# A change to a kernel

A Trainium2 kernel in Tile for eight cores. Each change is traced through the code before it is run; then its result is given, and at the end why.

## The inputs

From the reference program:

~~~python
kernel_name = 'mk_xattn_ffn_d1_seqx_r4_92d52c'
~~~

The reference program's inputs, by name, type and shape, before any split over the cores:

~~~text
x: bfloat16 [16, 256, 512]
ctx_2048: bfloat16 [16, 256, 512]
L0_ffn_W1: bfloat16 [2048, 512]
L0_ffn_W2: bfloat16 [512, 2048]
~~~

## The kernel

This version passes the check below.

~~~python
import numpy as np
from contextlib import ExitStack
import concourse.bass as bass
from concourse import mybir
from concourse.masks import make_identity
F32 = mybir.dt.float32
BF16 = mybir.dt.bfloat16
I16 = mybir.dt.int16
I32 = mybir.dt.int32
ALU = mybir.AluOpType
ACT = mybir.ActivationFunctionType
AX = mybir.AxisListType
P = 128
GROUPS = [list(range(8))]
ALL = ("core_a", "core_b", "hbm")
PSUM = bass.MemoryType.PSUM
def input_shard_spec():
    return {
        "x": (ALL, None, None),
        "ctx_2048": (ALL, None, None),
        "L0_ffn_W1": (ALL, None),
        "L0_ffn_W2": (None, ALL),
    }
LIMIT = 60.0
SEND = (mybir.EngineType.Pool,)
class Plan:
    HOP, SAME = 0.2, 0.13
    def __init__(self, slots):
        self.ops, self.slots = {}, slots
    def add(self, name, eng, dur, deps, fn, alloc=None, frees=(), bias=0.0):
        assert name not in self.ops, name
        self.ops[name] = dict(
            name=name, eng=eng, dur=dur, deps=list(deps), fn=fn, alloc=alloc, frees=list(frees), bias=bias
        )
    def run(self):
        ops = self.ops
        users = {n: [] for n in ops}
        for n, o in ops.items():
            for d in o["deps"]:
                users[d].append(n)
        freers = {}
        for n, o in ops.items():
            for a in o["frees"]:
                freers.setdefault(a, []).append(n)
        tail = {}
        def height(n):
            if n not in tail:
                o = ops[n]
                tail[n] = o["dur"] + o["bias"] + max([height(u) + self.HOP for u in users[n]], default=0.0)
            return tail[n]
        for n in ops:
            height(n)
        engine, end = {"ACT": 2.95, "Pool": 2.1}, {}
        rings = {tag: [] for tag in self.slots}
        todo = set(ops)
        while todo:
            best = None
            cands = []
            for n in todo:
                o = ops[n]
                if any(d not in end for d in o["deps"]):
                    continue
                engs = o["eng"] if isinstance(o["eng"], tuple) else (o["eng"],)
                start = max(engine.get(e, 0.0) for e in engs)
                for d in o["deps"]:
                    same = ops[d]["eng"] == o["eng"]
                    lag = 0.0 if (same and o["eng"] == "PE") else self.SAME if same else self.HOP
                    start = max(start, end[d] + lag)
                if o["alloc"]:
                    ring, k = rings[o["alloc"]], self.slots[o["alloc"]]
                    if len(ring) >= k:
                        fs = freers[ring[-k]]
                        if any(f not in end for f in fs):
                            continue
                        start = max(start, max(end[f] for f in fs) + 0.15)
                cands.append((start, n, engs))
            assert cands, sorted(todo)[:20]
            first = min(c[0] for c in cands)
            near = [c for c in cands if c[0] <= first + 0.35]
            start, n, engs = max(near, key=lambda c: (tail[c[1]] - 25.0 * (c[0] - first), c[1]))
            o = ops[n]
            o["fn"]()
            end[n] = start + o["dur"]
            o["start"] = start
            for e in engs:
                engine[e] = end[n]
            if o["alloc"]:
                rings[o["alloc"]].append(n)
            todo.remove(n)
        return end
class Kernel:
    def __init__(self, tc, ins, outs, es):
        self.tc, self.nc = tc, tc.nc
        self.x, self.ctx, self.w1, self.w2 = ins["x"], ins["ctx_2048"], ins["L0_ffn_W1"], ins["L0_ffn_W2"]
        self.out = outs[0]
        pool = lambda name, bufs, **kw: es.enter_context(tc.tile_pool(name=name, bufs=bufs, **kw))
        self.const = pool("const", 1)
        self.work = pool("work", 2)
        self.small = pool("small", 4)
        self.ps = {tag: pool("ps_" + tag, 2, space=PSUM) for tag in "saf"}
        self.v = {}
    def c(self, name, shape, dt):
        t = self.const.tile(shape, dt, name=name)
        self.v[name] = t
        return t
    def w(self, name, shape, dt, tag):
        t = self.work.tile(shape, dt, tag=tag, name=name)
        self.v[name] = t
        return t
    def s(self, name, n=1, dt=F32):
        t = self.const.tile([P, n], dt, name=name)
        self.v[name] = t
        return t
    def p(self, name, shape, dt, tag):
        t = self.ps[tag].tile(shape, dt, tag=tag, name=name)
        self.v[name] = t
        return t
    def send(self, dst, src, key, pattern="R p f -> S p R f"):
        recv = self.cc.sems[self.sent]
        self.sent += 1
        inc = self.cc.remote_dma_broadcast_einops(dst, src, remote_sem=recv, repeat=pattern)
        self.cc.wait_inc(recv, inc, acquire=[dst])
    def load(self):
        nc, c = self.nc, self.c
        xr = self.x[:, :, :].rearrange("b (u p) m -> p (b u) m", p=P)
        cr = self.ctx[:, :, :].rearrange("b (u p) m -> p (b u) m", p=P)
        self.xs = [c(f"x{t}", [P, 512], BF16)[:] for t in range(4)]
        self.call = c("call", [P, 4, 512], BF16)
        self.cs = [self.call[:, t] for t in range(4)]
        w1t, w2t = c("w1t", [P, 2, 512], BF16), c("w2t", [P, 4, 256], BF16)
        nc.sync.dma_start(out=self.xs[0], in_=xr[:, 0])
        nc.scalar.dma_start(out=w1t[:], in_=self.w1[:, :].rearrange("(j p) d -> p j d", p=P))
        nc.sync.dma_start(out=self.cs[0], in_=cr[:, 0])
        nc.scalar.dma_start(out=w2t[:], in_=self.w2[:, :].rearrange("(k p) f -> p k f", p=P))
        for t in range(1, 4):
            nc.sync.dma_start(out=self.xs[t], in_=xr[:, t])
        for t in range(1, 4):
            nc.sync.dma_start(out=self.cs[t], in_=cr[:, t])
        half = self.half = c("half", [P, 4], F32)
        nc.gpsimd.memset(half[:], -0.5)
        warm = c("warm", [P, 2], F32)
        nc.scalar.activation(warm[:, 0:1], half[:, 0:1], ACT.Exp)
        idf = c("idf", [P, P], F32)
        make_identity(nc, idf[:])
        self.idb = c("idb", [P, P], BF16)
        nc.vector.tensor_copy(self.idb[:], idf[:])
        self.ones = c("ones", [P, P], F32)
        nc.vector.memset(self.ones[:], 1.0)
        self.blk = c("blk", [P, 28], BF16)
        nc.gpsimd.memset(self.blk[:], 0.0)
        for j in range(4):
            nc.gpsimd.memset(self.blk[32 * j : 32 * j + 32, 12 + j : 13 + j], 1.0)
        self.mv = c("mv", [P, 4, 2], F32)
        self.ve = c("ve", [P, 4], F32)
        self.rs = c("rs", [P, 4], F32)
        self.qall = c("qall", [P, 4, 512], BF16)
        self.qn = [self.qall[:, t] for t in range(4)]
        self.vt = [c(f"vt{t}", [P, 4, 4, 33], BF16) for t in range(4)]
        self.xall = c("xall", [P, 4, 512], BF16)
        self.xa = [self.xall[:, t] for t in range(4)]
        self.at = [c(f"at{t}", [P, 4, P], BF16) for t in range(4)]
        self.x1 = [c(f"xx{t}", [P, 512], F32) for t in range(4)]
        self.xqt = [c(f"xqt{t}", [P, 4, P], BF16) for t in range(4)]
        self.g = 2 * [c(f"g{t}", [P, 16, P], BF16) for t in range(2)]
        self.gf = 2 * [c(f"gf{t}", [P, 16, P], BF16) for t in range(2)]
        for t in range(4):
            nc.gpsimd.memset(self.vt[t][:, :, :, 32:33], 1.0)
        self.parts = c("parts", [P, 8, 2], F32)
        self.all1 = c("all1", [P, 8, 1024], BF16)
        self.all2 = c("all2", [P, 8, 1024], BF16)
        self.yall = [c(f"yall{t}", [P, 8, 512], BF16) for t in range(4)]
        nc.vector.memset(self.xall[:], 0.0)
    def plan_norm1(self, t):
        nc, add = self.nc, self.plan.add
        def st():
            nc.vector.bn_stats(self.s(f"st{t}", 6)[:], self.xs[t])
        def ag():
            nc.vector.bn_aggr(self.mv[:, t, :], self.v[f"st{t}"][:])
        def ve():
            nc.gpsimd.tensor_scalar(self.ve[:, t : t + 1], self.mv[:, t, 1:2], 1e-5, None, ALU.add)
        def rs():
            nc.gpsimd.tensor_tensor(self.rs[:, t : t + 1], self.ve[:, t : t + 1], self.half[:, 0:1], ALU.pow)
        def ves():
            nc.gpsimd.tensor_scalar(self.ve[:, 1:4], self.mv[:, 1:4, 1], 1e-5, None, ALU.add)
        def rss():
            nc.gpsimd.tensor_tensor(self.rs[:, 1:4], self.ve[:, 1:4], self.half[:, 0:3], ALU.pow)
        def ap():
            nc.vector.tensor_scalar(
                self.qn[t], self.xs[t], self.mv[:, t, 0:1], self.rs[:, t : t + 1], ALU.subtract, ALU.mult
            )
        def vp():
            vp = self.p(f"vp{t}", [P, 512], BF16, "a")
            for c in range(4):
                nc.tensor.transpose(vp[:, c * P : (c + 1) * P], self.cs[t][:, c * P : (c + 1) * P], self.idb[:])
            self.have.add(f"vp{t}")
        def vc():
            nc.vector.tensor_copy(
                self.vt[t][:, :, :, 0:32], self.v[f"vp{t}"][:].rearrange("p (c h v) -> p c h v", c=4, h=4)
            )
            self.have.add(f"vt{t}")
        add(f"st{t}", "DVE", 0.6, [f"x{t}"] + (["ap0"] if t else []), st)
        add(f"ag{t}", "DVE", 0.08, [f"st{t}"], ag)
        if t == 0:
            add("ve0", "Pool", 0.18, ["ag0"], ve)
            add("rs0", "Pool", 0.51, ["ve0"], rs)
        if t == 3:
            add("ve", "Pool", 0.18, ["ag1", "ag2", "ag3"], ves)
            add("rs", "Pool", 0.52, ["ve"], rss)
        add(f"ap{t}", "DVE", 0.33, ["rs" if t else "rs0"], ap)
        add(f"vp{t}", "PE", 0.43, [f"c{t}"], vp, alloc="a")
        add(f"vc{t}", "DVE", 0.34, [f"vp{t}"], vc, frees=[f"vp{t}"])
        def sq(e, which, src):
            def go():
                e.tensor_tensor(self.c(f"sq{which}{t}", [P, 512], BF16)[:], src, src, ALU.mult)
            return go
        def nm(which):
            def go():
                if t == 0:
                    self.p("norm" + which, [16, 512], F32, "f")
                nc.tensor.matmul(
                    self.v["norm" + which][:],
                    self.blk[:, 12 - 4 * t : 28 - 4 * t],
                    self.v[f"sq{which}{t}"][:],
                    start=t == 0,
                    stop=t == 3,
                )
            return go
        add(f"sqq{t}", "DVE", 0.34, [f"ap{t}"], sq(nc.vector, "q", self.qn[t]))
        add(f"sqk{t}", "Pool", 1.11, [f"c{t}", "rs" if t > 1 else "rs0"], sq(nc.gpsimd, "k", self.cs[t]))
        for w in "qk":
            deps = [f"sq{w}{t}"] + ([f"nm{w}{t-1}"] if t else [f"sq{w}3"])
            add(f"nm{w}{t}", "PE", 0.43, deps, nm(w), alloc=None if t else "f")
    def plan_guard(self):
        nc, add = self.nc, self.plan.add
        def mx(i, which):
            def go():
                if "peaks" not in self.v:
                    self.c("peaks", [16, 2], F32)
                nc.vector.tensor_reduce(self.v["peaks"][:, i : i + 1], self.v["norm" + which][:], AX.X, ALU.max)
            return go
        def bad():
            prod = self.c("prod", [16, 1], F32)
            m = self.v["peaks"]
            nc.vector.tensor_tensor(prod[:], m[:, 0:1], m[:, 1:2], ALU.mult)
            self.c("bad", [16, 1], F32)
            nc.vector.tensor_scalar(self.v["bad"][:], prod[:], LIMIT * abs(LIMIT) * 32.0, None, ALU.is_gt)
        def fl():
            f = self.p("flagp", [1, 1], F32, "f")
            nc.tensor.matmul(f[:], self.v["bad"][:], self.ones[0:16, 0:1], start=True, stop=True)
        def fc():
            nc.vector.tensor_copy(self.c("flag", [1, 1], I32)[:], self.v["flagp"][:])
        def br():
            flag = self.nc.values_load(self.v["flag"][0:1, 0:1])
            with self.tc.If(flag > 0, preferred_fallthrough_block=False, name="guard"):
                self.safe_attention()
        for i, w in enumerate("qk"):
            add("peak" + w, "DVE", 0.6, [f"nm{w}3"], mx(i, w), frees=[f"nm{w}0"])
        add("bad", "DVE", 0.3, ["peakq", "peakk"], bad)
        add("flagp", "PE", 0.1, ["bad"], fl, alloc="f")
        add("flag", "DVE", 0.07, ["flagp"], fc, frees=["flagp"])
        add("branch", ("PE", "ACT", "DVE", "Pool"), 0.3, ["flag", "wc11", "wc21", "own"], br, bias=10.0)
    def safe_attention(self):
        nc, v = self.nc, self.v
        scale = float(1.0 / np.sqrt(32.0))
        def tile_body(t):
            one = bass.ds(t, 1)
            qn, ct = self.w("fqn", [P, 512], BF16, "hi"), self.w("fct", [P, 512], BF16, "lo")
            nc.vector.tensor_copy(qn[:].unsqueeze(1), self.qall[:, one, :])
            nc.vector.tensor_copy(ct[:].unsqueeze(1), self.call[:, one, :])
            vs = self.w("fvs", [P, 4, 4, 33], BF16, "fvs")
            vp = self.p("fvp", [P, 512], BF16, "f")
            for c in range(4):
                cols = slice(c * P, c * P + P)
                nc.tensor.transpose(vp[:, cols], ct[:, cols], self.idb[:])
            nc.vector.memset(vs[:, :, :, 32:33], 1.0)
            nc.vector.tensor_copy(vs[:, :, :, 0:32], vp[:].rearrange("p (c h v) -> p c h v", c=4, h=4))
            at = self.w("fat", [P, 4, P], BF16, "fat")
            with self.tc.For_i(0, 4) as mc:
                qm = self.w("fqm", [P, P], BF16, "m1")
                nc.vector.tensor_copy(qm[:], qn[:, bass.ds(mc * P, P)])
                am = self.w("fam", [P, P], BF16, "m2")
                for j in range(4):
                    rows = slice(32 * j, 32 * j + 32)
                    s = self.p(f"fs{j}", [P, 512], F32, "f")
                    nc.tensor.matmul(s[:], qm[rows, :], ct[rows, :], start=True, stop=True)
                    mx = self.small.tile([P, 1], F32, tag="fmx", name=f"fmx{j}")
                    nc.vector.tensor_reduce(mx[:], s[:], AX.X, ALU.max)
                    nc.vector.tensor_scalar(mx[:], mx[:], -scale, None, ALU.mult)
                    e = self.w(f"fe{j}", [P, 512], BF16, "fe")
                    nc.scalar.activation(e[:], s[:], ACT.Exp, bias=mx[:], scale=scale)
                    ep = self.p(f"fp{j}", [P, 512], BF16, "f")
                    for c in range(4):
                        nc.tensor.transpose(ep[:, c * P : (c + 1) * P], e[:, c * P : (c + 1) * P], self.idb[:])
                    et = self.w(f"ft{j}", [P, 512], BF16, "ft")
                    nc.vector.tensor_copy(et[:], ep[:])
                    o = self.p(f"fo{j}", [P, 33], F32, "f")
                    for c in range(4):
                        nc.tensor.matmul(o[:], et[:, c * P : (c + 1) * P], vs[:, c, j, :], start=c == 0, stop=c == 3)
                    rd = self.small.tile([P, 1], F32, tag="frd", name=f"frd{j}")
                    nc.vector.reciprocal(rd[:], o[:, 32:33])
                    nc.vector.tensor_scalar(am[:, rows], o[:, 0:32], rd[:], None, ALU.mult)
                nc.vector.tensor_copy(at[:, bass.ds(mc, 1), :], am[:].unsqueeze(1))
            xp = self.p("fx", [P, 512], BF16, "f")
            for mc in range(4):
                nc.tensor.transpose(xp[:, mc * P : (mc + 1) * P], at[:, mc, :], self.idb[:])
            nc.vector.tensor_copy(self.xall[:, one, :], xp[:].unsqueeze(1))
        with self.tc.For_i(0, 4) as t:
            tile_body(t)
        have = self.have
        for t in range(4):
            nc.vector.memset(self.cs[t], 0.0)
            if f"vt{t}" in have:
                nc.vector.memset(self.vt[t][:, :, :, 0:32], 0.0)
            elif f"vp{t}" in have:
                nc.vector.memset(v[f"vp{t}"][:], 0.0)
            for pr in range(2):
                if f"at{t}{pr}" in have:
                    nc.vector.memset(self.at[t][:, :, pr * 64 : pr * 64 + 64], 0.0)
                elif f"pv{t}{pr}" in have:
                    nc.vector.memset(v[f"pv{t}{pr}"][:], 0.0)
                    nc.vector.memset(v[f"pv{t}{pr}"][:, :, :, 32:33], 1.0)
                else:
                    for c in range(4):
                        if f"e{t}{pr}{c}" in have:
                            nc.vector.memset(v[f"pexp{t}{pr}"][:, c], 1.0)
                        elif f"s{t}{pr}{c}" in have:
                            nc.vector.memset(v[f"s{t}{pr}{c}"][:], 0.0)
    def plan_weights(self):
        nc, add, v = self.nc, self.plan.add, self.v
        flat = lambda w: v[f"w{w}t"][:].rearrange("p a b -> p (a b)")
        def ab(w):
            def go():
                if w == 1:
                    self.c("part", [P, 2], F32)
                nc.scalar.activation(
                    self.w(f"junk{w}", [P, 1024], BF16, "ab8")[:], flat(w), ACT.Abs, accum_out=v["part"][:, w - 1 : w]
                )
            return go
        def pw():
            nc.tensor.matmul(self.p("pw", [P, 2], F32, "f")[:], self.ones[:], v["part"][:], start=True, stop=True)
        def own():
            nc.vector.tensor_copy(self.c("own", [P, 2], F32)[:], v["pw"][:])
        def sendp():
            self.send(self.parts[:], v["own"][:], "parts")
        def tot():
            nc.vector.tensor_reduce(self.s("tot", 2)[:], self.parts[:].rearrange("p r f -> p f r"), AX.X, ALU.add)
        def mw():
            self.mw = self.s("mw", 2)
            nc.vector.tensor_scalar(self.mw[:], v["tot"][:], 1.0 / (2048 * 512), 1e-5, ALU.mult, ALU.max)
        def th():
            nc.vector.tensor_scalar(self.s("th", 2)[:], self.mw[:], 0.5, None, ALU.mult)
            nc.vector.tensor_scalar(self.s("nth", 2)[:], self.mw[:], -0.5, None, ALU.mult)
        def tp(w, h):
            def go():
                pt = self.p(f"wp{w}{h}", [P, 512], BF16, "f")
                src = flat(w)
                for i in range(4):
                    if w == 1:
                        k, j = (h * 4 + i) // 2, i % 2
                        b = src[:, j * 512 + k * P : j * 512 + k * P + P]
                    else:
                        j, k = h, i
                        b = src[:, k * 256 + j * P : k * 256 + j * P + P]
                    nc.tensor.transpose(pt[:, i * P : (i + 1) * P], b, self.idb[:])
            return go
        def cp(w, h):
            def go():
                if h == 0:
                    self.c(f"wt{w}", [P, 1024], BF16)
                nc.vector.tensor_copy(v[f"wt{w}"][:, h * 512 : h * 512 + 512], v[f"wp{w}{h}"][:])
            return go
        def hi(w):
            nc_e = nc.vector if w == 1 else nc.vector
            def go():
                nc_e.tensor_scalar(
                    self.w(f"hi{w}", [P, 1024], BF16, "hi")[:], v[f"wt{w}"][:], v["th"][:, w - 1 : w], None, ALU.is_gt
                )
            return go
        def lo(w):
            def go():
                nc.vector.tensor_scalar(
                    self.w(f"lo{w}", [P, 1024], BF16, "lo")[:], v[f"wt{w}"][:], v["nth"][:, w - 1 : w], None, ALU.is_lt
                )
            return go
        def tn(w):
            def go():
                nc.vector.tensor_tensor(self.c(f"mine{w}", [P, 1024], BF16)[:], v[f"hi{w}"][:], v[f"lo{w}"][:], ALU.subtract)
            return go
        def sw(w):
            def go():
                self.send((self.all1, self.all2)[w - 1][:], v[f"mine{w}"][:], f"all{w}")
            return go
        add("wab1", "ACT", 1.04, ["w1"], ab(1))
        add("wab2", "ACT", 1.04, ["w2", "wab1"], ab(2))
        add("pw", "PE", 0.1, ["wab1", "wab2"], pw, alloc="f")
        add("own", "DVE", 0.07, ["pw"], own, frees=["pw"])
        add("sendp", "Pool", 0.1, ["own"], sendp)
        add("parts", "DMA", 0.6, ["sendp"], lambda: None)
        add("tot", "DVE", 0.09, ["parts"], tot)
        add("mw", "DVE", 0.07, ["tot"], mw)
        add("th", "DVE", 0.14, ["mw"], th)
        for w in (1, 2):
            for h in range(2):
                add(f"wp{w}{h}", "PE", 0.43, [f"w{w}"], tp(w, h), alloc="f")
                add(f"wc{w}{h}", "DVE", 0.33, [f"wp{w}{h}"] + ([f"wc{w}0"] if h else []), cp(w, h), frees=[f"wp{w}{h}"])
            add(f"hi{w}", "DVE", 0.4, [f"wc{w}0", f"wc{w}1", "th"], hi(w))
            add(f"lo{w}", "DVE", 0.4, [f"wc{w}0", f"wc{w}1", "th"], lo(w))
            add(f"tn{w}", "DVE", 0.6, [f"hi{w}", f"lo{w}"], tn(w))
            add(f"sendw{w}", "Pool", 0.1, [f"tn{w}", "sendp" if w == 1 else "sendw1"], sw(w), bias=40.0 if w == 1 else 0.0)
            add(f"all{w}", "DMA", 6.0, [f"sendw{w}"], lambda: None)
    def plan_attention(self, t):
        nc, add, v = self.nc, self.plan.add, self.v
        def sc(pr, c):
            def go():
                s = self.p(f"s{t}{pr}{c}", [P, 2, 512], F32, "s")
                for i in range(2):
                    rows = slice(32 * (pr * 2 + i), 32 * (pr * 2 + i) + 32)
                    nc.tensor.matmul(
                        s[:, i, :],
                        self.cs[t][rows, c * P : (c + 1) * P],
                        self.qn[t][rows, :],
                        start=True,
                        stop=True,
                    )
                self.have.add(f"s{t}{pr}{c}")
            return go
        def ex(pr, c):
            def go():
                if c == 0:
                    self.w(f"pexp{t}{pr}", [P, 4, 2, 512], BF16, "pexp")
                nc.scalar.activation(
                    v[f"pexp{t}{pr}"][:, c], v[f"s{t}{pr}{c}"][:], ACT.Exp, scale=float(1.0 / np.sqrt(32.0))
                )
                self.have.add(f"e{t}{pr}{c}")
            return go
        def pv(pr):
            def go():
                pv = self.p(f"pv{t}{pr}", [P, 2, 4, 33], F32, "a")
                pexp = v[f"pexp{t}{pr}"]
                for i in range(2):
                    for mc in range(4):
                        for c in range(4):
                            nc.tensor.matmul(
                                pv[:, i, mc, :],
                                pexp[:, c, i, mc * P : (mc + 1) * P],
                                self.vt[t][:, c, pr * 2 + i, :],
                                start=c == 0,
                                stop=c == 3,
                            )
                self.have.add(f"pv{t}{pr}")
            return go
        def nr(pr):
            def go():
                pv = v[f"pv{t}{pr}"]
                rd = self.small.tile([P, 2, 4, 1], F32, tag="rd", name=f"rd{t}{pr}")
                nc.vector.reciprocal(rd[:], pv[:, :, :, 32:33])
                nc.vector.tensor_tensor(
                    self.at[t][:].rearrange("p m (i c) -> p i m c", c=32)[:, pr * 2 : pr * 2 + 2],
                    pv[:, :, :, 0:32],
                    rd[:].to_broadcast([P, 2, 4, 32]),
                    ALU.mult,
                )
                self.have.add(f"at{t}{pr}")
            return go
        for pr in range(2):
            for c in range(4):
                n = f"{t}{pr}{c}"
                add("s" + n, "PE", 0.35, [f"ap{t}", f"c{t}"] + self.last_s, sc(pr, c), alloc="s")
                add("e" + n, "ACT", 0.91, ["s" + n] + self.last_e, ex(pr, c), alloc=None if c else "pexp", frees=["s" + n])
                self.last_s, self.last_e = ["s" + n], ["e" + n]
            add(f"pv{t}{pr}", "PE", 0.95, [f"e{t}{pr}3", f"vc{t}"], pv(pr), alloc="a", frees=[f"e{t}{pr}0"])
            add(f"nr{t}{pr}", "DVE", 0.6, [f"pv{t}{pr}"], nr(pr), frees=[f"pv{t}{pr}"])
    def plan_quant1(self, t):
        nc, add, v = self.nc, self.plan.add, self.v
        def res():
            x1p, at = self.p(f"x1p{t}", [P, 512], F32, "a"), self.at[t]
            nc.tensor.matmul(x1p[:], self.idb[:], self.xs[t], start=True, stop=False, skip_group_check=True)
            nc.tensor.matmul(x1p[:], self.idb[:], self.xa[t], start=False, stop=False, skip_group_check=True)
            for mc in range(4):
                nc.tensor.matmul(
                    x1p[:, mc * P : (mc + 1) * P], at[:, mc, :], self.idb[:], start=False, stop=mc == 3, skip_group_check=True
                )
        def x1():
            nc.scalar.copy(self.x1[t][:], v[f"x1p{t}"][:])
        def st():
            nc.vector.bn_stats(self.s(f"bs{t}", 6)[:], v[f"x1p{t}"][:])
        def hi():
            nc.vector.tensor_reduce(self.s(f"hi_{t}")[:], self.x1[t][:], AX.X, ALU.max)
        def lo():
            nc.vector.tensor_reduce(self.s(f"lo_{t}")[:], self.x1[t][:], AX.X, ALU.min)
        def ag():
            nc.vector.bn_aggr(self.s(f"mv2{t}", 2)[:], v[f"bs{t}"][:])
        def ve():
            nc.gpsimd.tensor_scalar(self.s(f"ve2{t}")[:], v[f"mv2{t}"][:, 1:2], 1e-5, None, ALU.add)
        def r2():
            nc.gpsimd.tensor_tensor(self.s(f"r2{t}")[:], v[f"ve2{t}"][:], self.half[:, 0:1], ALU.pow)
        def ma():
            nc.vector.tensor_scalar(
                self.s(f"ma{t}")[:], v[f"hi_{t}"][:], v[f"mv2{t}"][:, 0:1], 1.0 / 127.0, ALU.subtract, ALU.mult
            )
        def mb():
            nc.vector.tensor_scalar(
                self.s(f"mb{t}")[:], v[f"lo_{t}"][:], v[f"mv2{t}"][:, 0:1], -1.0 / 127.0, ALU.subtract, ALU.mult
            )
        def mx():
            floor = float(1e-5 * np.sqrt(1e-5) / 127.0)
            nc.vector.tensor_scalar(self.s(f"mx{t}")[:], v[f"ma{t}"][:], v[f"mb{t}"][:], floor, ALU.max, ALU.max)
        def qs():
            nc.vector.reciprocal(self.s(f"qs{t}")[:], v[f"mx{t}"][:])
        def xi():
            nc.vector.tensor_scalar(
                self.w(f"xi{t}", [P, 512], I16, "xi")[:], self.x1[t][:], v[f"mv2{t}"][:, 0:1], v[f"qs{t}"][:], ALU.subtract, ALU.mult
            )
        def dq():
            nc.gpsimd.tensor_scalar(
                self.s(f"dq{t}")[:], v[f"mx{t}"][:], v[f"r2{t}"][:], self.mw[:, 0:1], ALU.mult, ALU.mult
            )
        def xq():
            nc.vector.tensor_scalar(self.w(f"xq{t}", [P, 512], BF16, "xq")[:], v[f"xi{t}"][:], v[f"dq{t}"][:], None, ALU.mult)
        def fl():
            pt = self.p(f"fl{t}", [P, 512], BF16, "a")
            for k in range(4):
                nc.tensor.transpose(pt[:, k * P : (k + 1) * P], v[f"xq{t}"][:, k * P : (k + 1) * P], self.idb[:])
        def xc():
            nc.vector.tensor_copy(self.xqt[t][:], v[f"fl{t}"][:].rearrange("p (k n) -> p k n", k=4))
        add(f"res{t}", "PE", 0.8, [f"nr{t}0", f"nr{t}1", "branch"], res, alloc="a")
        add(f"x1{t}", "ACT", 0.48, [f"res{t}"], x1, frees=[f"res{t}"])
        add(f"bs{t}", "DVE", 0.6, [f"res{t}"], st, frees=[f"res{t}"])
        add(f"hi_{t}", "DVE", 0.6, [f"x1{t}"], hi)
        add(f"lo_{t}", "DVE", 0.6, [f"x1{t}"], lo)
        add(f"av{t}", "DVE", 0.08, [f"bs{t}"], ag)
        add(f"ve2{t}", "Pool", 0.18, [f"av{t}"], ve)
        add(f"r2{t}", "Pool", 0.51, [f"ve2{t}"], r2)
        add(f"ma{t}", "DVE", 0.13, [f"hi_{t}", f"av{t}"], ma)
        add(f"mb{t}", "DVE", 0.13, [f"lo_{t}", f"av{t}"], mb)
        add(f"mx{t}", "DVE", 0.13, [f"ma{t}", f"mb{t}"], mx)
        add(f"qs{t}", "DVE", 0.08, [f"mx{t}"], qs)
        add(f"xi{t}", "DVE", 0.46, [f"qs{t}"], xi, alloc="xi")
        add(f"dq{t}", "Pool", 0.32, [f"mx{t}", f"r2{t}", "mw"], dq)
        add(f"xq{t}", "DVE", 0.27, [f"xi{t}", f"dq{t}"], xq, alloc="xq", frees=[f"xi{t}"])
        add(f"fl{t}", "PE", 0.3, [f"xq{t}"], fl, alloc="a", frees=[f"xq{t}"])
        add(f"xc{t}", "DVE", 0.34, [f"fl{t}"], xc, frees=[f"fl{t}"])
    def plan_ffn(self, t):
        nc, add, v = self.nc, self.plan.add, self.v
        late = t >= 2
        n = 8 if late else 4
        parts = 16 // n
        g, gf = self.g[t], self.gf[t]
        gain = 1.0 if late else 0.5
        on_pool = (1, 3) if late else (1, 2, 3)
        def up(q):
            def go():
                z = self.p(f"z{t}{q}", [P, n, P], F32, "s" if late else "f")
                for i in range(n):
                    f = q * n + i
                    r, j = f // 2, f % 2
                    for k in range(4):
                        o = k * 256 + j * P
                        nc.tensor.matmul(z[:, i, :], self.all1[:, r, o : o + P], self.xqt[t][:, k, :], start=k == 0, stop=k == 3)
            return go
        def tanh(q):
            def go():
                nc.scalar.activation(self.w(f"th{t}{q}", [P, n, P], F32, "tanh")[:], v[f"z{t}{q}"][:], ACT.Tanh, scale=0.5)
            return go
        def gg(q):
            def go():
                nc.vector.scalar_tensor_tensor(
                    g[:, q * n : q * n + n], v[f"th{t}{q}"][:], 1.0, v[f"z{t}{q}"][:], ALU.add, ALU.mult
                )
            return go
        def silu(q):
            def go():
                nc.scalar.activation(g[:, q * n : q * n + n], v[f"z{t}{q}"][:], ACT.Silu)
            return go
        def ab(q):
            def go():
                rn = self.w(f"rn{t}{q}", [P, 4, P], BF16, f"rn{t % 2}")
                a = self.w(f"ab{t}{q}", [P, n, P], BF16, "ab8" if late else "ab4") if late or q else rn
                nc.vector.tensor_scalar(a[:].bitcast(I16), g[:, q * n : q * n + n].bitcast(I16), 0x7FFF, None, ALU.bitwise_and)
                if late:
                    b = self.w(f"af{t}{q}", [P, 4, P], BF16, "af") if q else rn
                    nc.vector.tensor_tensor(b[:], a[:, 0:4], a[:, 4:8], ALU.max)
                    a = b
                if q:
                    nc.vector.tensor_tensor(rn[:], v[f"run{t}"][:], a[:], ALU.max)
                v[f"run{t}"] = rn
            return go
        def m1():
            run = v[f"run{t}"]
            m2 = self.w(f"m2{t}", [P, 2, P], BF16, "m2")
            nc.vector.tensor_tensor(m2[:], run[:, 0:2], run[:, 2:4], ALU.max)
            nc.vector.tensor_tensor(self.w(f"m1{t}", [P, P], BF16, "m1")[:], m2[:, 0], m2[:, 1], ALU.max)
        def gp():
            nc.tensor.transpose(self.p(f"gp{t}", [P, P], BF16, "a")[:], v[f"m1{t}"][:], self.idb[:])
        def hm():
            nc.vector.tensor_reduce(self.s(f"hm{t}")[:], v[f"gp{t}"][:], AX.X, ALU.max)
        def hc():
            nc.vector.tensor_scalar(self.s(f"hc{t}")[:], v[f"hm{t}"][:], 1e-5 / gain, 1.0 / 127.0, ALU.max, ALU.mult)
        def sf():
            nc.vector.reciprocal(self.s(f"sf{t}")[:], v[f"hc{t}"][:])
        def sb():
            nc.vector.tensor_copy(self.s(f"sb{t}", 1, BF16)[:], v[f"sf{t}"][:])
        def sp():
            nc.tensor.transpose(self.p(f"sp{t}", [P, P], BF16, "a")[:], v[f"sb{t}"][:].to_broadcast([P, P]), self.idb[:])
        def rsb():
            nc.vector.reciprocal(self.s(f"rsb{t}")[:], v[f"sb{t}"][:])
        def hd():
            nc.vector.tensor_scalar(self.s(f"hd{t}")[:], v[f"rsb{t}"][:], self.mw[:, 1:2], gain, ALU.mult, ALU.mult)
        def gi(q):
            def go():
                i = self.w(f"gi{t}{q}", [P, 4, P], I16, "gi")
                nc.vector.tensor_tensor(
                    i[:], g[:, q * 4 : q * 4 + 4], v[f"sp{t}"][:].unsqueeze(1).to_broadcast([P, 4, P]), ALU.mult
                )
            return go
        def gc(q):
            def go():
                e = nc.gpsimd if q in on_pool else nc.vector
                e.tensor_copy(gf[:, q * 4 : q * 4 + 4], v[f"gi{t}{q}"][:])
            return go
        halves = 2 if t == 3 else 1
        width = 512 // halves
        def dn(h, q):
            def go():
                if q == 0:
                    self.p(f"o2{t}{h}", [P, width], F32, "f")
                for f in range(q * 4, q * 4 + 4):
                    r, j = f // 2, f % 2
                    nc.tensor.matmul(
                        v[f"o2{t}{h}"][:],
                        gf[:, f, :],
                        self.all2[:, r, j * 512 + h * width : j * 512 + h * width + width],
                        start=f == 0,
                        stop=f == 15,
                    )
            return go
        def y(h):
            def go():
                nc.vector.scalar_tensor_tensor(
                    self.c(f"y{t}{h}", [P, width], BF16)[:],
                    v[f"o2{t}{h}"][:],
                    v[f"hd{t}"][:],
                    self.x1[t][:, h * width : (h + 1) * width],
                    ALU.mult,
                    ALU.add,
                )
            return go
        def ys(h):
            def go():
                self.send(self.yall[t][:, :, h * width : (h + 1) * width], v[f"y{t}{h}"][:], f"y{t}{h}")
            return go
        def out(h):
            def go():
                o = self.out[:, :, :].rearrange("(r b) (u p) m -> p b u r m", b=2, p=P)
                cols = slice(h * width, (h + 1) * width)
                nc.sync.dma_start(out=o[:, t // 2, t % 2, :, cols], in_=self.yall[t][:, :, cols])
            return go
        for q in range(parts):
            base = ["all1", f"xc{t}"] + (["e313"] if late else [])
            add(f"z{t}{q}", "PE", 0.066 * n * 4, base, up(q), alloc="s" if late else "f")
            if late:
                add(f"g{t}{q}", "ACT", 0.92, [f"z{t}{q}", "x13"] + ([f"g{t}0"] if q else []), silu(q), alloc=None if q else f"g{t % 2}", frees=[f"z{t}{q}"])
            else:
                add(f"th{t}{q}", "ACT", 0.48, [f"z{t}{q}"], tanh(q), alloc="tanh")
                add(f"g{t}{q}", "DVE", 0.61, [f"th{t}{q}"] + ([f"g{t}0"] if q else []), gg(q), alloc=None if q else f"g{t % 2}", frees=[f"z{t}{q}", f"th{t}{q}"])
            add(f"ab{t}{q}", "DVE", 0.9 if late else 0.55, [f"g{t}{q}"] + ([f"ab{t}{q-1}"] if q else []), ab(q))
        add(f"m1{t}", "DVE", 0.4, [f"ab{t}{parts-1}"], m1)
        add(f"gp{t}", "PE", 0.1, [f"m1{t}"], gp, alloc="a")
        add(f"hm{t}", "DVE", 0.2, [f"gp{t}"], hm, frees=[f"gp{t}"])
        add(f"hc{t}", "DVE", 0.07, [f"hm{t}"], hc)
        add(f"sf{t}", "DVE", 0.08, [f"hc{t}"], sf)
        add(f"sb{t}", "DVE", 0.07, [f"sf{t}"], sb)
        add(f"sp{t}", "PE", 0.1, [f"sb{t}"], sp, alloc="a")
        add(f"rsb{t}", "DVE", 0.07, [f"sb{t}"], rsb)
        add(f"hd{t}", "DVE", 0.13, [f"rsb{t}", "mw"], hd)
        for q in range(4):
            add(f"gi{t}{q}", "DVE", 0.33, [f"sp{t}"], gi(q), alloc="gi", frees=[f"sp{t}", f"g{t}0"])
            pool = q in on_pool
            add(f"gc{t}{q}", "Pool" if pool else "DVE", 0.55 if pool else 0.2, [f"gi{t}{q}"] + ([f"gc{t}0"] if q else []), gc(q), alloc=None if q else f"gf{t % 2}", frees=[f"gi{t}{q}"])
        for h in range(halves):
            for q in range(4):
                deps = [f"gc{t}{q}", "all2"] + ([f"dn{t}{h}{q-1}"] if q else [f"dn{t}{h-1}3"] if h else [])
                add(f"dn{t}{h}{q}", "PE", 1.05 / halves, deps, dn(h, q), alloc="f" if q == 0 else None, frees=[f"gc{t}0"])
            add(f"y{t}{h}", "DVE", 0.66 / halves, [f"dn{t}{h}3", f"hd{t}"], y(h), frees=[f"dn{t}{h}0"])
            order = [f"sendw2"] if t == 0 else [f"ys{t-1}0"] if h == 0 else [f"ys{t}{h-1}"]
            if t > 0 and h == 0:
                order = [f"ys{t-1}0"]
            add(f"ys{t}{h}", "Pool", 0.1, [f"y{t}{h}"] + order, ys(h))
            add(f"yr{t}{h}", "DMA", 3.0 / halves, [f"ys{t}{h}"], lambda: None)
            add(f"out{t}{h}", "DMA", 3.1 / halves, [f"yr{t}{h}"], out(h), bias=5.0 * (3 - t))
    def run(self):
        self.load()
        self.have, self.last_s, self.last_e, self.sent = set(), [], [], 0
        self.plan = plan = Plan({"s": 2, "a": 2, "f": 2, "pexp": 2, "xi": 2, "xq": 2, "tanh": 2, "gi": 2, "g0": 1, "g1": 1, "gf0": 1, "gf1": 1})
        for i, (n, d) in enumerate(
            [("x0", 2.2), ("w1", 3.1), ("c0", 3.55), ("w2", 4.3), ("x1", 4.75), ("x2", 5.15), ("x3", 5.5), ("c1", 5.95), ("c2", 6.35), ("c3", 6.75)]
        ):
            plan.add(n, "LD" + n, d, [], lambda: None)
        for t in range(4):
            self.plan_norm1(t)
        self.plan_guard()
        self.plan_weights()
        for t in range(4):
            self.plan_attention(t)
        for t in range(4):
            self.plan_quant1(t)
            self.plan_ffn(t)
        E = mybir.EngineType
        outs = [self.parts[:], self.all1[:], self.all2[:]] + [y[:] for y in self.yall]
        with self.tc.collective(replica_groups=GROUPS, shared_outs=outs, sems=8) as self.cc:
            with self.tc.manual_schedule(engines={E.PE, E.Activation, E.DVE, E.Pool}):
                self.end = plan.run()
def kernel(tc, ins, outs):
    with ExitStack() as es:
        Kernel(tc, ins, outs, es).run()
~~~

## The check

Each version is built for the chip and then run in the instruction-level simulator with its race detector on. The run must end, and the outputs must be finite and agree with the reference within bounds. A version can fail by a data race, a semaphore race, a deadlock, NaN or inf, wrong values, a read of memory that it has not written, or a refusal by the build. The simulator fills memory that was never written with NaN and refuses most reads of bytes that still belong to an earlier tile. Tile gives a tile its slot at its first write; tiles of one tag take their slots in the order in which the code first writes them, while other ready work may be reordered; a deadlock over slots is found when the kernel is built.

## Change 1, to the kernel above

~~~diff
--- before.py
+++ after.py
@@ -485,9 +485,9 @@
         def st():
             nc.vector.bn_stats(self.s(f"bs{t}", 6)[:], v[f"x1p{t}"][:])
         def hi():
-            nc.vector.tensor_reduce(self.s(f"hi_{t}")[:], self.x1[t][:], AX.X, ALU.max)
+            nc.vector.tensor_reduce(self.s(f"hi_{t}")[:], v[f"x1p{t}"][:], AX.X, ALU.max)
         def lo():
-            nc.vector.tensor_reduce(self.s(f"lo_{t}")[:], self.x1[t][:], AX.X, ALU.min)
+            nc.vector.tensor_reduce(self.s(f"lo_{t}")[:], v[f"x1p{t}"][:], AX.X, ALU.min)
         def ag():
             nc.vector.bn_aggr(self.s(f"mv2{t}", 2)[:], v[f"bs{t}"][:])
         def ve():
@@ -524,10 +524,10 @@
         def xc():
             nc.vector.tensor_copy(self.xqt[t][:], v[f"fl{t}"][:].rearrange("p (k n) -> p k n", k=4))
         add(f"res{t}", "PE", 0.8, [f"nr{t}0", f"nr{t}1", "branch"], res, alloc="a")
-        add(f"x1{t}", "ACT", 0.48, [f"res{t}"], x1, frees=[f"res{t}"])
+        add(f"x1{t}", "ACT", 0.48, [f"lo_{t}", f"hi_{t}", f"bs{t}"], x1, frees=[f"res{t}"])
         add(f"bs{t}", "DVE", 0.6, [f"res{t}"], st, frees=[f"res{t}"])
-        add(f"hi_{t}", "DVE", 0.6, [f"x1{t}"], hi)
-        add(f"lo_{t}", "DVE", 0.6, [f"x1{t}"], lo)
+        add(f"hi_{t}", "DVE", 0.6, [f"res{t}"], hi, frees=[f"res{t}"])
+        add(f"lo_{t}", "DVE", 0.6, [f"res{t}"], lo, frees=[f"res{t}"])
         add(f"av{t}", "DVE", 0.08, [f"bs{t}"], ag)
         add(f"ve2{t}", "Pool", 0.18, [f"av{t}"], ve)
         add(f"r2{t}", "Pool", 0.51, [f"ve2{t}"], r2)
@@ -535,11 +535,11 @@
         add(f"mb{t}", "DVE", 0.13, [f"lo_{t}", f"av{t}"], mb)
         add(f"mx{t}", "DVE", 0.13, [f"ma{t}", f"mb{t}"], mx)
         add(f"qs{t}", "DVE", 0.08, [f"mx{t}"], qs)
-        add(f"xi{t}", "DVE", 0.46, [f"qs{t}"], xi, alloc="xi")
+        add(f"xi{t}", "DVE", 0.46, [f"qs{t}", f"x1{t}"], xi, alloc="xi")
         add(f"dq{t}", "Pool", 0.32, [f"mx{t}", f"r2{t}", "mw"], dq)
         add(f"xq{t}", "DVE", 0.27, [f"xi{t}", f"dq{t}"], xq, alloc="xq", frees=[f"xi{t}"])
         add(f"fl{t}", "PE", 0.3, [f"xq{t}"], fl, alloc="a", frees=[f"xq{t}"])
-        add(f"xc{t}", "DVE", 0.34, [f"fl{t}"], xc, frees=[f"fl{t}"])
+        add(f"xc{t}", "DVE", 0.34, [f"fl{t}"], xc, frees=[f"fl{t}"], bias=(30.0, 20.0, 10.0, 0.0)[t])
     def plan_ffn(self, t):
         nc, add, v = self.nc, self.plan.add, self.v
         late = t >= 2
~~~

### Trace

1. The hunks, in order.
 - Hunk 1: `hi()` and `lo()` reduce `v[f"x1p{t}"][:]` (fp32 PSUM, [128, 512], tag "a") instead of `self.x1[t]` (fp32 SBUF).
 - Hunk 2: `x1{t}` now depends on `lo_{t}`, `hi_{t}`, `bs{t}`. `hi_{t}` and `lo_{t}` depend on `res{t}` and are listed as freers of it.
 - Hunk 3: `xi{t}` gains the dependency `x1{t}`. `xc{t}` gains a bias of 30, 20, 10, 0 for t = 0..3. No shape, tag, semaphore or pool size alters.

2. Are the new operands legal? `x1p{t}` is 512 fp32 per partition, 2048 bytes, exactly one bank. `tensor_reduce` runs on the Vector engine with one PSUM input and a [128, 1] SBUF output. The Trainium skill's PSUM page lets VectorE read PSUM at any dtype, with at most one tensor input from PSUM; here there is only one. `bn_stats` already reads the same tile on the same engine. Legal.

3. Is `x1p{t}` complete when `hi` reads it? `res()` issues six matmuls: two over all 512 columns and four over 128 columns each, the last with `stop=mc == 3`. All are emitted inside one `fn`, and `hi_{t}` has `[f"res{t}"]` as dependency, so the reduces are emitted after the sixth matmul. Tile records the write-to-read dependency and makes the wait. `v["x1p{t}"]` is set in `res()`, before any lookup.

4. Can Scalar's copy and Vector's reduces collide in the bank? Two engines on one bank and quadrant in one cycle would raise the collision error, reads against reads included. Tile serialises same-bank accesses of two engines within a tensor. The new order is bs, hi, lo in some order on DVE and then x1 on ACT, in one bank with nothing after it. Previously `x1` and `bs` were two such readers, so the pair count grows, but each pair is within the one tile and is ordered.

5. Who writes `self.x1[t]` before it is read? The readers are `xi()` and `y()`; `hi` and `lo` no longer read it. Before, `xi` reached `x1` through qs, mx, ma, hi. That path now ends at `res`, so it no longer forces `x1` first. The added `f"x1{t}"` in `xi`'s list restores it. For `y{t}{h}`, the chain is dn, gc, gi, sp, sb, sf, hc, hm, gp, m1, ab, g, z, xc, fl, xq, xi, x1. A read of unwritten `x1` would need `y` emitted before `xi`, which this chain excludes.

6. Is the dependency graph acyclic? `res` feeds bs, hi, lo; those feed x1; x1 feeds xi. bs feeds av; hi, lo, av feed ma and mb, then mx, qs, xi. Nothing in that set leads back to `res`. `g2*` and `g3*` still wait for `x13`, which needs res3, which needs nr30, nr31 and branch; none depends on late g. All names in the new lists are added in the same method, and `users` is built only in `run()`.

7. Slots of tag "a", two of them. `Plan.run` admits a new allocation only when every freer of `ring[-2]` is in `end`. For x1p0 the freers are now x10, bs00-style `bs0`, hi_0 and lo_0: all four readers. Example: ring [.., x1p0, fl0]; the next allocation needs all four emitted first. Had hi or lo been missing from the freers, a third tile could be emitted ahead of a reader and close a wait cycle; `frees=[f"res{t}"]` on both lines prevents that. Correction of a name: the stats operation is `bs0`, there is no `bs00`.

8. Can the planner run dry at its assert? x1p's freers allocate nothing, so they always become candidates. fl is freed by xc, which allocates nothing. sp is freed by the four gi, which need "gi" slots freed by gc; gc20 needs gf0, freed by dn000..dn003. But g20 takes g0 only after gi00..gi03 are emitted, so gi2 tiles cannot starve gi0. Likewise gi3 follows all gi1. A mix of gi2 with gi1 waits on dn0 only, which needs gc0 and an "f" slot; z0 and z1 release theirs through th and g. The new bias changes order but closes no such loop.

9. The bias raises ancestors of xc0, `branch` among them. Could the branch land where its tiles starve? In the branch, `fqn` and `fct` use tags "hi" and "lo" with two slots. Trouble needs hi1 and hi2, or lo1 and lo2, both written with tn1 and tn2 unemitted. After lo1 and hi1, tn1 starts about 0.13 later than hi2 or lo2 could; the score penalty is 25 × 0.13 = 3.25, while tn1's tail carries sendw1's 40 plus all1's path, now without xc in it, against their tails through all2 only. For "f": wp11 and wp21 precede through wc11 and wc21, pw through own, both norms through the peaks, flagp through flag, and z0 needs xc0, which follows the branch. No outside "f" tile is pending.

10. Does the branch still repair the right state if it moves? `self.have` is filled as each `fn` is emitted, and `safe_attention` tests it at emission. So at, pv, e, s, vt and vp are each chosen from the actual emitted state. One branch is `memset(v[f"vp{t}"][:], 0.0)` on bf16 PSUM, reached only if the branch falls between vp and vc; the printed lines do not settle the exact moment, though the branch waits on the whole norm chain and all four engines.

11. Untracked work tags: "rn0" for t=2 follows g20, hence gi0 and m10; "m1" for t=2 follows gp0 likewise. The "ab4", "af" and "m2" tiles are consumed in the function that writes them. The sends stay chained sendp, sendw1, sendw2, ys00, ys10, ys20, ys30, ys31: eight, matching `sems=8`.

12. Values: `x1` is an fp32 copy of fp32 PSUM, so max and min are unchanged. `mv2`, `qs` and `xi` see the same numbers.

13. Weighing: no certain fault appears. The riskiest new access is the pair of PSUM reduces beside slot reuse of "a", closed by `frees=[f"res{t}"]` on both. The remaining doubt is the greedy order under the new bias, with a deadlock at build as the likeliest failure. A pass is forecast.

Verdict before the run: it passes the check (chance of passing: 88 in 100).

### Result

The version passed the check.

## Why change 1 passed

A near version read memory that it had not written, or went out of bounds:

~~~text
concourse.bass_interp.WorkerFailure: Worker process crashed during simulation: 1 (exit code 1), 3 (exit code 1), 4 (exit code 1), 5 (exit code 1), 6 (exit code 1), 7 (exit code 1), 8 (exit code 1)
Worker 1 raised RuntimeError: Attempt to read data for sbuf tensor xx0_161 (id: 32) accessed memory that's uninitialized
(The other workers' errors are in this exception's `raised`, and on stderr.)
~~~

From that version to this one:

~~~diff
--- before.py
+++ after.py
@@ -525,5 +525,5 @@
             nc.vector.tensor_copy(self.xqt[t][:], v[f"fl{t}"][:].rearrange("p (k n) -> p k n", k=4))
         add(f"res{t}", "PE", 0.8, [f"nr{t}0", f"nr{t}1", "branch"], res, alloc="a")
-        add(f"x1{t}", "ACT", 0.48, [f"res{t}"], x1, frees=[f"res{t}"])
+        add(f"x1{t}", "ACT", 0.48, [f"lo_{t}", f"hi_{t}", f"bs{t}"], x1, frees=[f"res{t}"])
         add(f"bs{t}", "DVE", 0.6, [f"res{t}"], st, frees=[f"res{t}"])
         add(f"hi_{t}", "DVE", 0.6, [f"res{t}"], hi, frees=[f"res{t}"])
@@ -536,5 +536,5 @@
         add(f"mx{t}", "DVE", 0.13, [f"ma{t}", f"mb{t}"], mx)
         add(f"qs{t}", "DVE", 0.08, [f"mx{t}"], qs)
-        add(f"xi{t}", "DVE", 0.46, [f"qs{t}"], xi, alloc="xi")
+        add(f"xi{t}", "DVE", 0.46, [f"qs{t}", f"x1{t}"], xi, alloc="xi")
         add(f"dq{t}", "Pool", 0.32, [f"mx{t}", f"r2{t}", "mw"], dq)
         add(f"xq{t}", "DVE", 0.27, [f"xi{t}", f"dq{t}"], xq, alloc="xq", frees=[f"xi{t}"])
~~~

The easiest place to break was the write of `self.x1[t]` ahead of its reads. In the kernel before the change `hi_{t}` and `lo_{t}` read `self.x1[t]` and depended on `x1{t}`, so `xi` reached `x1` through `qs`, `mx`, `ma`, `hi_`. Once the two reduces read `v[f"x1p{t}"]`, that path stops at `res{t}`. The planner calls each `fn` in an order bound by the listed dependencies and the slots, and without `x1{t}` in `xi`'s list neither puts `x1` before `xi`, so `xi()` could be emitted before `x1()`. Tile orders a read only after writes already emitted; an earlier-emitted read finds unwritten bytes. The planner's part follows from the code of `Plan.run`; Tile's part agrees with the message.

The line that holds is `add(f"xi{t}", "DVE", 0.46, [f"qs{t}", f"x1{t}"], xi, alloc="xi")`.

The near version has `[f"qs{t}"]` alone there and `x1{t}` after `res{t}` only. Its message, a read of uninitialized `xx0_161`, names the tile made by `c(f"xx{t}", [P, 512], F32)` for t = 0, which is `self.x1[0]`. The reader is not named, but the dependencies put `y00` after `xi0`, so any read of `self.x1[0]` ahead of its write means that `xi0` was emitted ahead of `x10`. The new `x1` dependencies on `lo_`, `hi_` and `bs` alone would not protect `xi`.

On a chip. No chip run of this version is shown, and a pass in the simulator leaves that open.

The trace in hindsight. The forecast was right. Step 5 decided it: it saw that the path through `hi` was gone and that `f"x1{t}"` in `xi`'s list restores the order, and it carried this on to `y`. Step 7's "bs00-style" name was corrected within the step. Step 7 is false where it says that without `hi` or `lo` among the freers a third tile could be emitted ahead of a reader, and step 13 repeats it: `x1{t}` is still a freer and now depends on `lo_{t}`, `hi_{t}` and `bs{t}`, so its emission alone implies theirs. Step 9 is right that no outside "f" tile is pending, but it leaves out `wp10` and `wp20`, which are covered through the `wc{w}0` dependency of `wc{w}1`. Its words "now without xc in it" are false as a change: no path from `all1` led through `xc` before either. Step 9's 3.25 is 25 × 0.13, correct, and 0.13 is the planner's own `SAME`. Step 10 left the branch's moment open. The result settles the doubt over a slot deadlock under the new bias.

To carry over. When a reduction is moved from an SBUF copy to its PSUM source in a planner that emits by listed dependencies, check that every remaining reader of the copy still names, directly or through a chain, the operation that writes it.
